# A change to a kernel

A Trainium2 kernel in raw Bass. Each change is traced through the code before it is run; then its result is given, and at the end why.

## The inputs

The reference program's inputs, by name, type and shape:

~~~text
L0_attn_x: float32 [16, 256, 128]
L0_attn_w_attn: float32 [128, 384]
L0_attn_b_attn: float32 [384]
L0_attn_w_proj: float32 [128, 128]
L0_attn_b_proj: float32 [128]
L0_ffn_router_w: float32 [128, 8]
L0_ffn_router_b: float32 [8]
L0_ffn_w1: float32 [8, 128, 1024]
L0_ffn_b1: float32 [8, 1024]
L0_ffn_w2: float32 [8, 512, 128]
L0_ffn_b2: float32 [8, 128]
L1_attn_Wq: float32 [128, 128]
L1_attn_Wk: float32 [128, 128]
L1_attn_Wv: float32 [128, 128]
L1_attn_Wo: float32 [128, 128]
L1_attn_gn_weight: float32 [128]
L1_attn_gn_bias: float32 [128]
L1_ffn_wqkv: float32 [2, 128, 1536]
L1_ffn_q_scale: float32 [2, 64]
L1_ffn_k_scale: float32 [2, 64]
L1_ffn_wo: float32 [2, 512, 128]
L1_ffn_ln_g: float32 [2, 128]
L1_ffn_ln_b: float32 [2, 128]
L1_ffn_w1: float32 [2, 128, 682]
L1_ffn_b1: float32 [2, 682]
L1_ffn_w2: float32 [2, 341, 128]
L1_ffn_b2: float32 [2, 128]
~~~

## The kernel

This version passes the check below. Parts that the changes do not touch are left out, as marked.

~~~python
import numpy as np
from contextlib import ExitStack
from dataclasses import dataclass
from typing import Callable
import concourse.bass as bass
from concourse import mybir
F32 = mybir.dt.float32
BF16 = mybir.dt.bfloat16
ACT = mybir.ActivationFunctionType
ALU = mybir.AluOpType
AX = mybir.AxisListType
P = 128
B, T = 16, 256
N = B * T
MASKED = -1e30
LH, LD, WIN = 8, 64, 64
# ... lines 17 to 21 left out
HCH = [(0, 128), (128, 128), (256, HID - 256)]
class Shared:
    pass
def ds(start, size):
    return bass.ds(start, size)
# ... lines 27 to 66 left out
def runs(u, total):
    return not isinstance(u, int) or 0 <= u < total
def is_first(u):
    return isinstance(u, int) and u == 0
def at_least(u, n):
    return not isinstance(u, int) or u >= n
def local_attention(nc, g, sem, room, layer, prev, turn=0, load_table=True, tail=None, head=None):
    U = B * CH
    S0, B0, H0 = turn * U, turn * B, turn * 16 * B
    wq, wo, tab = g.l1_wqkv[layer], g.l1_wo[layer], g.l1_tab[layer]
    qk_ps, qkT_ps, pt_ps, z_ps = g.bank[0], g.bank[1], g.bank[5], g.bank[7][:, 0:T]
    v_ps, ol = g.bank[2][:, 0:T], (g.bank[2][:, T:2 * T], g.bank[6][:, 0:T])
    s_ps, s_pair, ls = (g.bank[3], g.bank[4]), g.bank_pair3[:, :, 0:T], g.bank_pair3[:, :, T:T + 2]
    sq, t1, t2, t3, ss, lnn, rn, qk, v, hT = (room[x] for x in ("sq", "t1", "t2", "t3", "ss", "lnn", "rn", "qk", "v", "hT"))
    nm, rl, pr, pt, o0, oT = (room[x] for x in ("nm", "rl", "pr", "pt", "o0", "oT"))
# ... lines 82 to 84 left out
    scaled, turned, qk_ready, s_ready, nm_ready = sem("scaled"), sem("turned"), sem("qk_ready"), sem("s_ready"), sem("nm_ready")
    p_ready, rl_ready, normed, ptp_ready, pt_ready = sem("p_ready"), sem("rl_ready"), sem("normed"), sem("ptp_ready"), sem("pt_ready")
    vp_ready, v_ready, ol_ready, o0_ready, o_ready = sem("vp_ready"), sem("v_ready"), sem("ol_ready"), sem("o0_ready"), sem("o_ready")
    wo_ready, z_ready, masked = sem("wo_ready"), sem("z_ready"), sem("masked")
    mm = nc.tensor.matmul
    def tokens(x, b):
        return x[:, ds(b * T, T)] if not isinstance(b, int) else x[:, b * T:(b + 1) * T]
# ... lines 92 to 114 left out
    def tensor_body(pe, i, only=None):
# ... lines 116 to 231 left out
    def scalar_body(act, i, only=None):
        for s, b, k, j in steps(i):
# ... lines 234 to 267 left out
            if runs(u, U):
# ... lines 269 to 271 left out
                for h in range(2):
                    for t in range(2):
                        ins = act.activation(pr[:, j % 2, h, t * P:(t + 1) * P], s_ps[h][:, t * P:(t + 1) * P], ACT.Exp,
                                             bias=nm[:, j % 2, h, t:t + 1], accum_out=ls[:, h, t:t + 1])
# ... lines 276 to 287 left out
    def vector_body(dve, i, only=None):
# ... lines 289 to 341 left out
    def free(eng, bank):
        last = (rotated, qk_ready, o_ready, rl_ready, rl_ready, pt_ready, o_ready, z_ready)
# ... lines 344 to 349 left out
def constants():
# ... lines 351 to 367 left out
    by_tile = lambda m: m.reshape(2, P, LD).transpose(1, 0, 2)
# ... lines 369 to 377 left out
    up, down = gam ** pos[None].astype(np.float64) * r8, gam ** -pos[None].astype(np.float64)
# ... lines 379 to 385 left out
    f["ident32"] = eye
    seen = np.triu(np.ones((P, P)))
    f["tri_01"] = np.concatenate([seen, seen], 1)
# ... lines 389 to 395 stand in the diff
    f["block_of"] = np.tile(np.arange(BLOCKS), (P, 1))
    q, n = np.arange(P)[:, None], np.arange(P)[None]
    own_first = np.where((q < WIN) & (n >= WIN), P + q - n, q - n)
# ... lines 399 to 402 left out
def layer_norm(nc, g, sem, room, src, dst, center, mean, shift=False, gain=None, bias=None, load=None, prev=None, load_table=True, turn=0, shifted=0, gained=0, feed=None, banks=((0, 1, 2, 3), (4, 5)), within=None, then=None):
    W = 2 * T
# ... lines 405 to 408 left out
    S0, SH0, G0 = turn * U, shifted * U, gained * U
    sq, lnv, rstd = (room[x] for x in ("norm_sq", "norm_lnv", "norm_rstd"))
    h_zero, h_low, h_ready, c_ready, sq_ready = sem("h_zero"), sem("h_low"), sem("h_ready"), sem("c_ready"), sem("sq_ready")
    var_ready, ln_ready, r_ready, normed_ready, done = sem("var_ready"), sem("ln_ready"), sem("r_ready"), sem("normed_ready"), sem("done")
# ... lines 413 to 511 left out
        for (engine, at), ks in within["when"].items():
# ... lines 513 to 517 left out
        if bank in banks[0]:
            eng.wait_ge(normed_ready, S0 + U - NB + banks[0].index(bank) + 1)
        elif bank in banks[1]:
# ... lines 521 to 526 left out
def gated_ffn(nc, g, sem, room, layer, last, prev, turn=0, then=None):
    W = 2 * T
    U = N // W
    NC = len(HCH)
    S0 = turn * U
    w1, b1, w2, b2 = g.l1_w1[layer], g.l1_b1[layer], g.l1_w2[layer], g.l1_b2[layer]
    gl, y = room["gl"], room["y"]
    up_ready, gl_ready, y_ready, down_ready, z_ready, x_ready = (sem(x) for x in ("up_ready", "gl_ready", "y_ready", "down_ready", "z_ready", "x_ready"))
# ... lines 535 to 606 left out
        if bank in down_bank:
# ... lines 608 to 611 left out
def carve(space, shapes, at=0):
# ... lines 613 to 619 left out
def store(nc, g, x_out, stored, prev):
    W = 2 * T
# ... lines 622 to 627 left out
def layers(nc, g, begin, late, l0_tab, r1_tab, x_out, stored):
    W = 2 * T
    with ExitStack() as ctx:
# ... lines 631 to 637 left out
        def sb(name, shape, dt=F32):
            if name in scratch:
                return scratch[name]
            if name not in held:
                held[name] = ctx.enter_context(nc.sbuf_tensor(f"route_{name}", shape, dt))
            return held[name]
# ... lines 644 to 650 left out
        space = ctx.enter_context(nc.sbuf_tensor("space", [P, sum(int(np.prod(d)) for d in att.values())], F32))
# ... lines 652 to 654 left out
        scratch, at = carve(space, moe)
        g.moe_room = scratch["room"]
        norm_room, at = carve(space, norm)
        ss_room, at = carve(space, small, at)
        assert at <= end
        ss_room.update(carve(space, dict(pr=[4, 2, TRI]))[0])
        behind, at = carve(g.big_rest, {**norm, "gl": [len(HCH), W]})
# ... lines 662 to 701 left out
def project_residual(nc, g, sem, w, bias, banks, prev, turn):
    W = 2 * T
    S0 = turn * (N // W)
    out_ready, x_ready = sem("out_ready"), sem("x_ready")
# ... lines 706 to 723 left out
        if bank in banks:
# ... lines 725 to 731 left out
def small_head_softmax(nc, g, sem, room, w, tab, bias, prev, room_free):
    U = B * EACH
    SLOTS = 4
    head_ps, ol = g.bank[0], g.bank[1][:, 0:T]
    s_ps = ((g.bank[2], g.bank[3]), (g.bank[4], g.bank[5]))
    s_pair = (g.bank_pair2, g.bank_pair4)
    pt_ps = (g.bank[6], g.bank[7])
    hT, xb, turn, qk, qz, vm, nm, ls, rl, pr = (room[x] for x in ("hT", "xb", "turn", "qk", "qz", "vm", "nm", "ls", "rl", "pr"))
# ... lines 740 to 744 left out
     s_ready, nm_ready, p_ready, rl_ready, normed, pt_ready, pt_low, pt_high, pv_ready, out_ready) = (sem(x) for x in names)
    mm = nc.tensor.matmul
    def tokens(x, b):
        return x[:, ds(b * T, T)] if not isinstance(b, int) else x[:, b * T:(b + 1) * T]
# ... lines 749 to 757 left out
    def tensor(pe):
# ... lines 759 to 775 left out
        def body(i):
            for s, b, k, e in steps(i):
                if runs(s, U):
                    jj, bank = e // 2, s_ps[e % 2]
# ... lines 780 to 815 left out
                if e % 2 and runs(u, U):
                    kk, ee = place(k, e, 5)
                    jj = ee // 2
# ... lines 819 to 826 left out
                    for q0, col, n, kt in ((0, 0, T, 0), (P, T, P, 1)):
                        for q in range(4):
                            cs = slice(32 * q, 32 * q + 32)
# ... lines 830 to 872 left out
    def scalar(act):
        act.wait_ge(v_zero, 1)
        def biased(b):
# ... lines 876 to 878 left out
            for n in range(2):
                cs = slice(n * T, (n + 1) * T)
# ... lines 881 to 891 left out
        def body(i):
            for s, b, k, e in steps(i):
                u = s - 1
                if runs(u, U):
# ... lines 896 to 899 left out
                    for t, (c0, c1) in enumerate(((0, P), (P, TRI))):
                        for h in range(2):
                            ins = act.activation(pr[:, ee % SLOTS, h, c0:c1], s_ps[ee % 2][h][:, c0:c1], ACT.Exp,
                                                 bias=nm[:, ee % 2, t, h:h + 1], accum_out=ls[:, ee % 2, t, h:h + 1])
# ... lines 904 to 922 left out
    def vector(dve):
# ... lines 924 to 938 left out
        def body(i):
            for s, b, k, e in steps(i):
                if runs(s, U):
# ... lines 942 to 945 left out
                    dve.tensor_reduce(nm[:, e % 2, 1, :], s_pair[e % 2][:, :, P:TRI], AX.X, ALU.max, negate=True).then_inc(nm_ready, 1)
                u = s - 1
                if runs(u, U):
                    kk, ee = place(k, e, 1)
                    dve.wait_ge(p_ready, u + 1)
# ... lines 951 to 954 left out
                if runs(u, U):
                    kk, ee = place(k, e, 3)
                    dve.wait_ge(pt_ready, u + 1)
                    if at_least(u, 4):
                        dve.wait_ge(pv_ready, 4 * of(b, e, 3) + ee // 2 - 1)
# ... lines 960 to 974 left out
        for jj in range(4):
            queries(0, 0, jj)
        rounds(dve, 1, B // 2 - 1, 2, body)
    def there(eng, s):
        eng.wait_ge(out_ready, 2 * s + 2)
    def free(eng, bank):
        last = ((turned, B), (out_ready, B), (p_ready, U), (p_ready, U), (p_ready, U), (p_ready, U), (pt_low, U), (pt_high, U))
        eng.wait_ge(*last[bank])
    return Stage(sync=nothing, tensor=tensor, scalar=scalar, vector=vector, gpsimd=gpsimd, there=there, free=free)
def retention(nc, g, sem, room, w, tab, prev, room_free):
# ... lines 985 to 998 stand in the diff
    def steps(i):
        for k in range(2):
            for r in range(ROUNDS):
                yield 2 * (2 * i + k) + r, 2 * i + k, k, r
    def tensor(pe):
        def project(b):
            if at_least(b, 1):
                pe.wait_ge(turned, b)
# ... lines 1007 to 1014 left out
        def values(b):
# ... lines 1016 to 1018 left out
            if at_least(b, 1):
                pe.wait_ge(st_ready, b)
# ... lines 1021 to 1023 left out
        def keys_by_token(b, k):
            pe.wait_ge(qk_ready, b + 1)
            pe.wait_ge(v_ready, b + 1)
            nc.tensor.transpose(kt_ps, qk[:, k, T:T + P], g.ident32).then_inc(ktp_ready, 1)
        def state(b):
            pe.wait_ge(kt_ready, b + 1)
            mm(st_ps, kt[:, :], vn[:, :], start=True, stop=True).then_inc(stp_ready, 1)
        def body(i):
            for s, b, k, r in steps(i):
                if r == 0 and runs(b, B):
                    keys_by_token(b, k)
                if runs(b, B):
                    pe.wait_ge(kz_ready, 4 * b + 2 * r + 2)
                    if is_first(s):
                        for bank in range(3, 7):
# ... lines 1039 to 1044 stand in the diff
                            for q in range(4):
                                rs = slice(32 * q, 32 * q + 32)
                                ins = mm(s_ps[q][:, cs], kz[rs, k, 2 * r + jl, t * P:(t + 1) * P], qk[rs, k, t * P:(t + 1) * P],
                                         start=(jl == 0 and t == 0), stop=(jl == 1 and t == 1), skip_group_check=True)
                    ins.then_inc(s_ready, 1)
                if r == 1 and runs(b + 1, B):
                    values(b + 1)
# ... lines 1052 to 1057 stand in the diff
                            prev.free(pe, (2, 7)[bb])
                        if at_least(bb, 2):
                            pe.wait_ge(out_ready, bb - 1)
                    for jl in range(2):
                        jj = 2 * rr + jl
                        for t in range(2):
                            for q in range(4):
                                ins = mm(ol[kk][32 * q:32 * q + 32, t * P:(t + 1) * P], vm[:, kk, t, jj * P + 32 * q:jj * P + 32 * q + 32],
                                         pr[:, rr, jl, q, t * P:(t + 1) * P], start=(jj == 0 and t == 0), stop=False, skip_group_check=True)
                        ins.then_inc(pv_ready, 1)
                    if rr == 1:
                        pe.wait_ge(st_ready, bb + 1)
                        mm(ol[kk][:, P:T], st[:, kk, :], qk[:, kk, P:T], start=False, stop=True, skip_group_check=True).then_inc(ol_ready, 1)
# ... lines 1071 to 1078 left out
    def gpsimd(pool):
        def carry(b):
# ... lines 1081 to 1086 left out
            pool.tensor_copy(hT[:, :], tokens(g.hn, b)).then_inc(h_ready, 1)
            pool.wait_ge(h_ready, b + 1)
        def rotate(b, k):
            pool.wait_ge(turned, b + 1)
            pool.tensor_tensor(t2[:, :], turn[:, :], tab[:, 1, :], ALU.mult).then_inc(t2_ready, 1)
            pool.wait_ge(t2_ready, b + 1)
            if at_least(b, 2):
# ... lines 1094 to 1105 stand in the diff
        carry(0)
        rotate(0, 0)
        rounds(pool, 1, B // 2 - 1, 1, body)
    def scalar(act):
        def values(b, k):
            act.wait_ge(vp_ready, b + 1)
            if at_least(b, 2):
                act.wait_ge(pv_ready, 4 * (b - 1))
            for t in range(2):
                dst = vm[:, k, t, :].rearrange("p (j x) -> p j x", j=4)[:, :, 0:P].rearrange("p j (g y) -> p j g y", g=4)[:, :, :, 0:SD]
                src = v_ps[:, t * P:(t + 1) * P].rearrange("p (g j d) -> p j g d", g=4, j=4)
                act.activation(dst, src, ACT.Copy)
            act.activation(vn[:, :], v_ps[:, 0:P], ACT.Copy).then_inc(v_ready, 1)
        def keys(b, k, jj):
            act.wait_ge(qk_ready, b + 1)
            if at_least(b, 2):
                act.wait_ge(s_ready, ROUNDS * (b - 1))
            act.activation(kz[:, k, jj, :], qk[:, k, T:2 * T], ACT.Copy, scale=g.own8[:, jj:jj + 1]).then_inc(kz_ready, 1)
        def keys_by_token(b):
            act.wait_ge(ktp_ready, b + 1)
# ... lines 1126 to 1144 stand in the diff
            keys(0, 0, jj)
        rounds(act, 1, B // 2 - 1, 2, body)
    def vector(dve):
        def rotate(b):
# ... lines 1149 to 1151 left out
            dve.tensor_tensor(t1[:, :], head_ps, tab[:, 0, :], ALU.mult)
            dve.stream_shuffle(turn[:, :], head_ps, [lane ^ 4 for lane in range(32)]).then_inc(turned, 1)
        def state(b, k):
            dve.wait_ge(stp_ready, b + 1)
            if at_least(b, 2):
                dve.wait_ge(ol_ready, b - 1)
            dve.scalar_tensor_tensor(st[:, k, :], st_ps, float(SD), g.head_mean, ALU.mult, ALU.mult).then_inc(st_ready, 1)
        def body(i):
            for s, b, k, r in steps(i):
                if runs(b, B):
                    dve.wait_ge(s_ready, s + 1)
# ... lines 1163 to 1169 stand in the diff
                    rotate(b + 2)
        rotate(0)
        rotate(1)
        rounds(dve, 1, B // 2 - 1, 2, body)
# ... lines 1174 to 1180 stand in the diff
TILES = N // P
BLOCKS = TILES + EX - 1
def norm_and_route(nc, g, sem, sb, turn, begin=None, feed=None):
    W = 2 * T
    U = N // W
    PER = W // P
    NB = 3
    GROUPS = ((0, 1), (1, 2), (2, 4), (4, 6), (6, 8))
    LAST = len(GROUPS) - 1
    CHUNK = 8
# ... lines 1191 to 1193 left out
    S0, G0, ONE = (turn - 1) * U, (turn - 1) * len(GROUPS), turn - 1
# ... lines 1195 to 1197 left out
    logit, score = sb("logit", [P, MOST, EX]), sb("score", [P, MOST, EX])
    top, top2 = sb("top", [P, MOST]), sb("top2", [P, MOST])
    onehot = sb("onehot", [P, TILES, EX], BF16)
    count = sb("count", [P, MOST, EX])
    taken = sb("taken", [P, len(GROUPS) + 1, EX])
    added = sb("added", [P, EX])
    total = sb("total", [P, TILES, EX])
    pos, low, whole, high = sb("pos", [P, TILES]), sb("low", [P, TILES]), sb("whole", [P, TILES]), sb("high", [P, TILES])
    whole_i, full_i = sb("whole_i", [P, TILES], I32), sb("full_i", [P, EX], I32)
# ... lines 1207 to 1225 stand in the diff
    def sync(sp):
        if begin is not None:
            loads(sp)
        rows = g.rows.rearrange("(p t) c -> p t c", t=TILES)
        for u in range(U):
            sp.wait_ge(xt_ready, S0 + u + 1)
            sp.dma_start(rows[:, PER * u:PER * (u + 1), :], xt[:, PER * u:PER * (u + 1), :]).then_inc(g.rows_stored, 16)
    def tensor(pe):
        mm = nc.tensor.matmul
        for s in range(U + 5):
            if s < U:
# ... lines 1237 to 1246 left out
                mm(cb[s % NB], g.center, part(g.x, s), start=True, stop=True).then_inc(c_ready, 1)
            u = s - 1
            if 0 <= u < U:
# ... lines 1250 to 1254 left out
                mm(vb[u % 2], g.mean, sq[:, u % 4, :], start=True, stop=True).then_inc(var_ready, 1)
            u = s - 3
            if 0 <= u < U:
# ... lines 1258 to 1273 left out
                for k in range(PER):
                    t = PER * u + k
                    at = t - PER * GROUPS[n][0]
# ... lines 1277 to 1279 left out
            if n is not None:
                t0, t1 = (PER * u for u in GROUPS[n])
                k = t1 - t0
                if n == LAST:
                    pe.wait_ge(taken_ready, G0 + LAST + 1)
                    mm(count_ps, g.ones, taken[:, LAST + 1, :], start=True, stop=True, skip_group_check=True).then_inc(count_ready, 1)
                pe.wait_ge(onehot_ready, G0 + n + 1)
                if n >= 1:
                    pe.wait_ge(taken_ready, G0 + n)
                    pe.wait_ge(rank_read, G0 + n)
                mm(rank_ps[:, 0:k, :], g.ones, taken[:, n, :].unsqueeze(1).to_broadcast([P, k, EX]), start=True, stop=False, skip_group_check=True)
                mm(rank_ps[:, 0:k, :], g.before, onehot[:, t0:t1, :], start=False, stop=False, skip_group_check=True)
                for d in range(1, k):
                    ins = mm(rank_ps[:, d:k, :], g.ones16, onehot[:, t0:t1 - d, :], start=False, stop=(d == k - 1), skip_group_check=True)
# ... lines 1294 to 1302 stand in the diff
            act.preload_act_table_set(LN_EXP)
        for s in range(U + 4):
            u = s - 4
            if u >= 0:
                act.wait_ge(xt_ps, S0 + u + 1)
                act.activation(xt[:, PER * u:PER * (u + 1), :].rearrange("p t c -> p (t c)"), xt_bank, ACT.Copy).then_inc(xt_ready, 1)
            u = s - 2
            if 0 <= u < U:
# ... lines 1311 to 1313 left out
                act.activation(lnv[:, u % 2, :], vb[u % 2], ACT.Ln, bias=g.tiny[:, 2:3]).then_inc(ln_ready, 1)
# ... lines 1315 to 1318 left out
                act.activation(sq[:, s % 4, :], cb[s % NB], ACT.Square).then_inc(sq_ready, 1)
            if 0 <= u < U:
                act.wait_ge(ln_ready, S0 + u + 1)
# ... lines 1322 to 1327 stand in the diff
            links[0] += 1
            ins.then_inc(step, 1)
            dve.wait_ge(step, links[0])
        def choose(n):
            u0, u1 = GROUPS[n]
            t0, t1 = PER * u0, PER * u1
            k = t1 - t0
            each = lambda x: x.unsqueeze(1).to_broadcast([P, k, EX])
            one = lambda x: x.unsqueeze(2).to_broadcast([P, k, EX])
            lg, sc = logit[:, 0:k, :], score[:, 0:k, :]
            dve.wait_ge(logits_ready, S0 + u1)
            dve.tensor_tensor(lg, lg_ps[:, 0:k, :], each(g.router_b), ALU.add).then_inc(logged, 1)
# ... lines 1340 to 1344 left out
            dve.tensor_tensor(onehot[:, t0:t1, :], sc, one(top2[:, 0:k]), ALU.is_equal).then_inc(onehot_ready, 1)
            link(dve.tensor_tensor(count[:, 0:k, :], sc, one(top2[:, 0:k]), ALU.is_equal))
            link(dve.reduce_sum(added[:, :], count[:, 0:k, :].rearrange("p t e -> p e t"), AX.X))
            dve.tensor_tensor(taken[:, n + 1, :], taken[:, n, :], added[:, :], ALU.add).then_inc(taken_ready, 1)
            dve.wait_ge(taken_ready, G0 + n + 1)
        def place(n):
            t0, t1 = (PER * u for u in GROUPS[n])
            k = t1 - t0
            dve.wait_ge(rank_ready, G0 + n + 1)
            dve.wait_ge(onehot_ready, G0 + n + 1)
            dve.tensor_tensor(total[:, 0:k, :], rank_ps[:, 0:k, :], onehot[:, t0:t1, :], ALU.mult).then_inc(rank_read, 1)
            dve.wait_ge(rank_read, G0 + n + 1)
# ... lines 1357 to 1360 left out
            dve.scalar_tensor_tensor(low[:, t0:t1], whole[:, t0:t1], -float(P), pos[:, t0:t1], ALU.mult, ALU.add).then_inc(low_ready, 1)
        def first_blocks():
            dve.wait_ge(count_ready, ONE + 1)
# ... lines 1364 to 1372 left out
        for s in range(U + 5):
# ... lines 1374 to 1377 left out
            if 0 <= u < U:
                dve.wait_ge(r_ready, S0 + u + 1)
                dve.tensor_tensor(part(g.hn, u), cb[u % NB], rstd[:, u % 4, :], ALU.mult).then_inc(normed_ready, 1)
            if s == 2:
                rest_there(dve)
                link(dve.memset(taken[:, 0, :], 0.0))
            n = ends_with.get(s - 4)
            if n is not None:
                if n == LAST:
                    first_blocks()
                place(n)
# ... lines 1389 to 1413 stand in the diff
        eng.wait_ge(ids_ready, ONE + 1)
    def aimed(eng):
        eng.wait_ge(targets_ready, ONE + 1)
    return Stage(sync=sync, tensor=tensor, scalar=scalar, vector=vector, gpsimd=gpsimd, there=there, free=None), listed, aimed
def experts(nc, g, sem, turn, prev, listed, aimed):
    WC = FH // P
    U = N // (2 * T)
    UP, DOWN = 2 * FH + 2 * WC, FH + P
    DEEP, LAG = 4, 7
    S0 = (turn - 1) * BLOCKS
    sizes_of = (("xb", DEEP * P), ("xT", 2 * P), ("sg", 2 * FH), ("y", 2 * FH), ("out", DEEP * P))
    room, at = {}, 0
    for name, n in sizes_of:
        room[name] = g.moe_room[:, at:at + n].rearrange("p (k c) -> p k c", k=DEEP if name in ("xb", "out") else 2)
        at += n
    xb, xT, sg, y, out = (room[name] for name, n in sizes_of)
    xb_ready = [sem(f"xb_ready{k}") for k in range(DEEP)]
    stored = g.scattered
# ... lines 1432 to 1439 stand in the diff
        return stored[k], 16 * (in_turn[k] * (turn - 1) + u // DEEP + 1)
    def expert_of(eng, u):
        return eng.value_load(g.block_expert[0:1, u:u + 1], min_val=0, max_val=EX - 1)
    def gpsimd(pool):
        listed(pool)
        pool.wait_ge(g.rows_stored, 16 * U * turn)
        for s in range(BLOCKS + LAG):
            if s < BLOCKS:
                if s >= DEEP:
                    pool.wait_ge(xT_ps, S0 + s - DEEP + 1)
                pool.indirect_dma_start(out=xb[:, s % DEEP, :], out_offset=None, in_=g.rows,
                                        in_offset=bass.IndirectOffsetOnAxis(ap=g.ids[:, s:s + 1], axis=0)).then_inc(xb_ready[s % DEEP], 16)
            u = s - LAG
            if u >= 0:
                if u == 0:
                    aimed(pool)
                pool.wait_ge(out_ready, S0 + u + 1)
                pool.indirect_dma_start(out=g.token_y, out_offset=bass.IndirectOffsetOnAxis(ap=g.targets[:, u:u + 1], axis=0),
# ... lines 1458 to 1466 stand in the diff
            if s < BLOCKS:
                pe.wait_ge(xb_ready[s % DEEP], 16 * (in_turn[s % DEEP] * (turn - 1) + s // DEEP + 1))
                if s >= 1:
                    pe.wait_ge(xT_ready, S0 + s)
                nc.tensor.transpose(g.bank[0][:, 0:P], xb[:, s % DEEP, :], g.ident32).then_inc(xT_ps, 1)
            u, m = s - 1, (s - 1) % 2
            if 0 <= u < BLOCKS:
                pe.wait_ge(up_staged, S0 + u + 1)
# ... lines 1475 to 1484 stand in the diff
                pe.wait_ge(y_ready, S0 + u + 1)
                if u >= 2:
                    pe.wait_ge(out_ready, S0 + u - 1)
                for c in range(WC):
# ... lines 1489 to 1518 stand in the diff
        prev.there(dve, 0)
        for s in range(BLOCKS + 3):
            u, m = s - 3, (s - 3) % 2
            if u >= 0:
# ... lines 1523 to 1525 left out
                dve.tensor_tensor(out[:, u % DEEP, :], down_ps[m][:, 0:P], w_down[m][:, FH:DOWN], ALU.add).then_inc(out_ready, 1)
            u, m = s - 1, (s - 1) % 2
            if 0 <= u < BLOCKS:
                e = expert_of(dve, u)
                if u >= 2:
                    dve.wait_ge(out_ready, S0 + u - 1)
                dve.tensor_copy(w_down[m], g.l0_w2[:, ds(e * DOWN, DOWN)]).then_inc(down_staged, 1)
                dve.wait_ge(sg_ready, S0 + u + 1)
# ... lines 1534 to 1540 stand in the diff
            eng.wait_ge(*scattered(u))
    return Stage(sync=nothing, tensor=tensor, scalar=scalar, vector=vector, gpsimd=gpsimd, there=there, free=None)
def collect(nc, g, sem, turn, prev):
    Q = TILES // 4
    S0 = (turn - 1) * Q
    banks = (6, 7)
    yt = g.z[:, :].rearrange("p (t c) -> p t c", t=TILES)
    turned, x_ready = sem("turned"), sem("x_ready")
# ... lines 1549 to 1553 left out
    def tensor(pe, q):
# ... lines 1555 to 1559 left out
        ins.then_inc(turned, 1)
    def vector(dve, q):
        dve.wait_ge(turned, S0 + q + 1)
        x = g.x[:, q * 4 * P:(q + 1) * 4 * P]
        dve.scalar_tensor_tensor(x, g.bank[banks[q % 2]], 0.5, x, ALU.mult, ALU.add).then_inc(x_ready, 1)
# ... lines 1565 to 1567 left out
        if bank in banks:
# ... lines 1569 to 1575 left out
def split_columns(t, sizes):
    out, at = {}, 0
# ... lines 1578 to 1585 left out
def program(nc, x_in, common_in, early_in, late_in, const_in, const16_in, x_out):
    f, b = constants()
    f, b = ({k: v.shape[1] for k, v in c.items()} for c in (f, b))
    with ExitStack() as ctx:
        def sb(name, shape, dt=F32):
            return ctx.enter_context(nc.sbuf_tensor(name, shape, dt))
# ... lines 1592 to 1594 left out
        c32, c16 = split_columns(cf, f), split_columns(cb, b)
# ... lines 1596 to 1600 left out
        g.tiny = c32["tiny"]
        g.l1_base = c32["l1_base"]
        g.l0_tab = c32["l0_tab"]
        g.r1_tab = c32["r1_tab"]
        g.head_center = c32["head_center"]
        g.head_mean = c32["head_mean"]
        g.before, g.ones16 = c16["before"], c16["ones16"]
        g.ident32 = c32["ident32"]
# ... lines 1609 to 1615 stand in the diff
        g.below8 = c32["below8"].rearrange("p (a b) -> p a b", a=EX)
        g.ident = c16["ident"]
        g.tri_q = c16["tri_q"]
# ... lines 1619 to 1621 left out
        g.l0_w1 = w["l0_w1"]
# ... lines 1623 to 1637 left out
        g.l1_b1 = w["l1_b1"]
        g.l1_w2 = w["l1_w2"]
        g.l1_b2 = w["l1_b2"]
# ... lines 1641 to 1647 stand in the diff
        tabs = sb("tabs", [P, 2, 2, 2 * T])
        l0_tab, r1_tab = (x.rearrange("p (a n) -> p a n", a=2) for x in (g.l0_tab, g.r1_tab))
        base = g.l1_base.rearrange("p (a t n d) -> p a t n d", a=2, t=2, n=2)
# ... lines 1651 to 1665 left out
        def first_loads(sp):
            sp.dma_start(cf[:, 0:HEAD], const_in[:, 0:HEAD]).then_inc(head_there, 16)
            for q in range(4):
                sp.dma_start(g.x[:, q * N // 4:(q + 1) * N // 4], x_in[:, q * N // 4:(q + 1) * N // 4]).then_inc(x_there[q], 16)
# ... lines 1670 to 1680 left out
        def scaled_tabs(pool):
            pool.wait_ge(g.early_there, 16)
            for l in range(2):
                for a in range(2):
                    for n in range(2):
                        at = ((l * 2 + a) * 2 + n) * LD
# ... lines 1687 to 1725 left out
        wl.append(np.stack([m.reshape(P, CH, P) for m in (q, k, v)], 1).reshape(P, -1))
# ... lines 1727 to 1741 left out
    for name, keys in (("common", COMMON), ("early", EARLY), ("late", LATE)):
# ... lines 1743 to 1757 left out
~~~

## The check

Each version is built for the chip and then run in the instruction-level simulator with its race detector on. The run must end, and the outputs must be finite and agree with the reference within bounds. A version can fail by a data race, a semaphore race, a deadlock, NaN or inf, wrong values, a read of memory that it has not written, or a refusal by the build. The simulator fills memory that was never written with NaN and refuses most reads of bytes that still belong to an earlier tile.

## Change 1, to the kernel above

~~~diff
--- before.py
+++ after.py
@@ -389,7 +389,8 @@
     f["own8"] = (ch[:, None] % 32 // SD == np.arange(4)[None]).astype(np.float32)
     b["tri_q"] = (1 - seen.T) * MASKED
     f["spare"] = N + 1 + np.arange(BLOCKS)[None] * P + np.arange(P)[:, None]
-    f["id_of"] = 1 + np.arange(P)[:, None] * TILES + np.arange(TILES)[None]
+    f["row_of"] = np.arange(P)[:, None] * TILES
+    f["tile_of"] = np.tile(1 + np.arange(TILES), (P, 1))
     f["row_in_block"] = np.tile(np.arange(P), (P, 1))
     f["below8"] = np.tile((np.arange(EX)[None] < np.arange(EX)[:, None]).reshape(1, -1), (P, 1))
     f["down8"] = np.tile(8.0 - np.arange(8), (P, 1))
@@ -985,14 +986,14 @@
     ROUNDS = 2
     head_ps, side_ps = g.bank[0], g.bank[1]
     v_ps, kt_ps, st_ps = side_ps[:, 0:T], side_ps[:, T:T + P], side_ps[:, T + P:2 * T]
-    s_ps = g.bank[3:7]
+    s_ps, s_ps_last = g.bank[3:7], g.bank[6]
     ol = (g.bank[2], g.bank[7])
     hT, turn, qk, kz, vm, vn, kt, st, t1, t2 = (room[x] for x in ("hT", "turn", "qk", "kz", "vm", "vn", "kt", "st", "t1", "t2"))
     pr = g.z[:, :].rearrange("p (r j q n) -> p r j q n", r=ROUNDS, j=2, q=4)
     names = ("v_zero", "h_ready", "proj_ready", "vp_ready", "v_ready", "turned", "t2_ready", "qk_ready", "kz_ready", "ktp_ready", "kt_ready",
-             "stp_ready", "st_ready", "s_ready", "p_ready", "pv_ready", "ol_ready", "out_ready")
+             "stp_ready", "st_ready", "s_ready", "p_ready", "last_there", "p_last", "pv_ready", "ol_ready", "out_ready")
     (v_zero, h_ready, proj_ready, vp_ready, v_ready, turned, t2_ready, qk_ready, kz_ready, ktp_ready, kt_ready,
-     stp_ready, st_ready, s_ready, p_ready, pv_ready, ol_ready, out_ready) = (sem(x) for x in names)
+     stp_ready, st_ready, s_ready, p_ready, last_there, p_last, pv_ready, ol_ready, out_ready) = (sem(x) for x in names)
     mm = nc.tensor.matmul
     def tokens(x, b):
         return x[:, ds(b * T, T)] if not isinstance(b, int) else x[:, b * T:(b + 1) * T]
@@ -1039,6 +1040,7 @@
                             prev.free(pe, bank)
                     if at_least(s, 1):
                         pe.wait_ge(p_ready, 2 * s)
+                        pe.wait_ge(last_there, s)
                     for jl in range(2):
                         for t in range(2):
                             cs = slice(jl * T + t * P, jl * T + (t + 1) * P)
@@ -1052,6 +1054,7 @@
                 bb, kk, rr = (b, k, 0) if r else (b - 1, 1 - k, 1)
                 if runs(bb, B):
                     pe.wait_ge(p_ready, 2 * s)
+                    pe.wait_ge(p_last, s)
                     if rr == 0:
                         pe.wait_ge(v_ready, bb + 1)
                         if isinstance(bb, int) and bb < 2:
@@ -1094,12 +1097,22 @@
                 pool.wait_ge(ol_ready, b - 1)
             pool.tensor_tensor(qk[:, k, :], t1[:, :], t2[:, :], ALU.add).then_inc(qk_ready, 1)
             pool.wait_ge(qk_ready, b + 1)
+        def last_group(s, r):
+            pool.wait_ge(last_there, s + 1)
+            x = pr[:, r, :, 3, :]
+            pool.tensor_tensor(x, x, g.tri_01.unsqueeze(1).to_broadcast([P, 2, T]), ALU.mult).then_inc(p_last, 1)
+            pool.wait_ge(p_last, s + 1)
         def body(i):
             for k in range(2):
                 b = 2 * i + k
                 if runs(b + 1, B):
                     carry(b + 1)
+                if runs(b, B):
+                    last_group(2 * b, 0)
+                if runs(b + 1, B):
                     rotate(b + 1, 1 - k)
+                if runs(b, B):
+                    last_group(2 * b + 1, 1)
         room_free(pool)
         pool.memset(vm, 0.0).then_inc(v_zero, 1)
         pool.wait_ge(v_zero, 1)
@@ -1126,19 +1139,24 @@
             if at_least(b, 1):
                 act.wait_ge(stp_ready, b)
             act.activation(kt[:, :], kt_ps, ACT.Copy).then_inc(kt_ready, 1)
+        def last_group(s, r):
+            act.wait_ge(s_ready, s + 1)
+            if at_least(s, 2):
+                act.wait_ge(pv_ready, 2 * (s - 1))
+            act.activation(pr[:, r, :, 3, :], s_ps_last.rearrange("p (j n) -> p j n", j=2), ACT.Copy).then_inc(last_there, 1)
         def body(i):
             for s, b, k, r in steps(i):
-                if r == 0:
-                    if runs(b, B):
-                        keys_by_token(b)
-                    if runs(b - 1, B):
-                        act.wait_ge(ol_ready, b)
-                        act.activation(tokens(g.hn, b - 1), ol[1 - k][:, 0:T], ACT.Copy).then_inc(out_ready, 1)
-                    if runs(b + 1, B):
-                        for jj in range(4):
-                            keys(b + 1, 1 - k, jj)
+                if r == 0 and runs(b, B):
+                    keys_by_token(b)
+                if runs(b, B):
+                    last_group(s, r)
+                if r == 0 and runs(b - 1, B):
+                    act.wait_ge(ol_ready, b)
+                    act.activation(tokens(g.hn, b - 1), ol[1 - k][:, 0:T], ACT.Copy).then_inc(out_ready, 1)
                 if r == 1 and runs(b + 1, B):
                     values(b + 1, 1 - k)
+                    for jj in range(4):
+                        keys(b + 1, 1 - k, jj)
         act.wait_ge(v_zero, 1)
         values(0, 0)
         for jj in range(4):
@@ -1163,7 +1181,7 @@
                     if at_least(s, 2):
                         dve.wait_ge(pv_ready, 2 * (s - 1))
                     for jl in range(2):
-                        dve.tensor_tensor(pr[:, r, jl, :, :], g.bank_quad3[:, :, jl * T:(jl + 1) * T], g.tri_01.unsqueeze(1).to_broadcast([P, 4, T]), ALU.mult).then_inc(p_ready, 1)
+                        dve.tensor_tensor(pr[:, r, jl, 0:3, :], g.bank_trio3[:, :, jl * T:(jl + 1) * T], g.tri_01.unsqueeze(1).to_broadcast([P, 3, T]), ALU.mult).then_inc(p_ready, 1)
                 if r == 0 and runs(b, B):
                     state(b, k)
                 if r == 1 and runs(b + 2, B):
@@ -1174,7 +1192,7 @@
     def there(eng, s):
         eng.wait_ge(out_ready, 2 * s + 2)
     def free(eng, bank):
-        last = {0: (turned, B), 1: (st_ready, B), 2: (out_ready, B), 7: (out_ready, B)}
+        last = {0: (turned, B), 1: (st_ready, B), 2: (out_ready, B), 6: (last_there, 2 * B), 7: (out_ready, B)}
         eng.wait_ge(*last.get(bank, (p_ready, 4 * B)))
     return Stage(sync=nothing, tensor=tensor, scalar=scalar, vector=vector, gpsimd=gpsimd, there=there, free=free)
 EX, FH = 8, 512
@@ -1207,19 +1225,19 @@
     full, below = sb("full", [P, EX]), sb("below", [P, EX, EX])
     begins, ends = sb("begins", [P, EX]), sb("ends", [P, EX])
     owner, owned = sb("owner", [P, BLOCKS, EX]), sb("owned", [P, BLOCKS])
-    in_block = sb("in_block", [P, TILES, BLOCKS])
-    empty = sb("empty", [P, BLOCKS])
+    in_block, counted = sb("in_block", [P, TILES, BLOCKS], BF16), sb("counted", [P, TILES, 2, BLOCKS], BF16)
+    found, empty = sb("found", [P, BLOCKS]), sb("empty", [P, BLOCKS])
     xt = g.moe_room[:, 0:TILES * P].rearrange("p (t c) -> p t c", c=P)
-    in_row = g.hn[:, :].rearrange("p (t r) -> p t r", r=P)
+    in_row = g.hn[:, 0:N // 2].bitcast(BF16).rearrange("p (t r) -> p t r", r=P)
     names = ("c_ready", "sq_ready", "var_ready", "ln_ready", "r_ready", "normed_ready", "xt_ps", "xt_ready", "logits_ready", "logged",
-             "onehot_ready", "taken_ready", "rank_ready", "rank_read", "low_ready", "row_ready", "count_ready", "in_block_ready", "ids_ps",
+             "onehot_ready", "taken_ready", "rank_ready", "rank_read", "low_ready", "row_ready", "count_ready", "in_block_ready", "by_row", "by_tile", "ids_ps",
              "step", "table_ready", "ids_ready", "targets_ready")
     (c_ready, sq_ready, var_ready, ln_ready, r_ready, normed_ready, xt_ps, xt_ready, logits_ready, logged,
-     onehot_ready, taken_ready, rank_ready, rank_read, low_ready, row_ready, count_ready, in_block_ready, ids_ps,
+     onehot_ready, taken_ready, rank_ready, rank_read, low_ready, row_ready, count_ready, in_block_ready, by_row, by_tile, ids_ps,
      step, table_ready, ids_ready, targets_ready) = (sem(x) for x in names)
     cb, vb = g.bank[0:NB], g.bank[NB:NB + 2]
     lg_ps, rank_ps = (g.bank[k][:, 0:MOST * EX].rearrange("p (t e) -> p t e", e=EX) for k in (5, 6))
-    count_ps, id_ps = g.bank[5][:, 0:EX], g.bank[5][:, 0:BLOCKS]
+    count_ps, id_ps = g.bank[5][:, 0:EX], g.bank[5][:, 0:2 * BLOCKS].rearrange("p (a s) -> p a s", a=2)
     xt_bank = g.bank[7]
     def part(x, s):
         return x[:, s * W:(s + 1) * W]
@@ -1294,9 +1312,11 @@
                 ins.then_inc(rank_ready, 1)
         for t in range(TILES):
             if t % CHUNK == 0:
-                pe.wait_ge(in_block_ready, ONE * (TILES // CHUNK) + t // CHUNK + 1)
-            pe.wait_ge(row_ready, ONE * TILES + t + 1)
-            ins = mm(id_ps, in_row[:, t, :], in_block[:, t, :], start=(t == 0), stop=(t == TILES - 1), skip_group_check=True)
+                pe.wait_ge(by_row, ONE * (TILES // CHUNK) + t // CHUNK + 1)
+                pe.wait_ge(by_tile, ONE * (TILES // CHUNK) + t // CHUNK + 1)
+            if t % PER == 0:
+                pe.wait_ge(row_ready, S0 + t // PER + 1)
+            ins = mm(id_ps, in_row[:, t, :], counted[:, t, :, :], start=(t == 0), stop=(t == TILES - 1), skip_group_check=True)
         ins.then_inc(ids_ps, 1)
     def scalar(act):
         if begin is not None:
@@ -1322,6 +1342,10 @@
                 if u >= 4:
                     act.wait_ge(normed_ready, S0 + u - 3)
                 act.activation(rstd[:, u % 4, :], lnv[:, u % 2, :], ACT.Exp, scale=-0.5).then_inc(r_ready, 1)
+        for c in range(TILES // CHUNK):
+            act.wait_ge(in_block_ready, ONE * (TILES // CHUNK) + c + 1)
+            ts = slice(c * CHUNK, (c + 1) * CHUNK)
+            act.activation(counted[:, ts, 0, :], in_block[:, ts, :], ACT.Copy, scale=g.row_of[:, 0:1]).then_inc(by_row, 1)
     def vector(dve):
         links = g.route_links
         def link(ins):
@@ -1389,25 +1413,31 @@
             if ends_with.get(s - 3) is not None:
                 choose(ends_with[s - 3])
         link(dve.tensor_tensor(high[:, :], high[:, :], whole[:, :], ALU.add))
-        for t in range(0, TILES, CHUNK):
-            dve.tensor_tensor(in_block[:, t:t + CHUNK, :], g.block_of.unsqueeze(1).to_broadcast([P, CHUNK, BLOCKS]),
-                              high[:, t:t + CHUNK].unsqueeze(2).to_broadcast([P, CHUNK, BLOCKS]), ALU.is_equal).then_inc(in_block_ready, 1)
+        for c in range(TILES // CHUNK):
+            ts = slice(c * CHUNK, (c + 1) * CHUNK)
+            dve.tensor_tensor(in_block[:, ts, :], g.block_of.unsqueeze(1).to_broadcast([P, CHUNK, BLOCKS]),
+                              high[:, ts].unsqueeze(2).to_broadcast([P, CHUNK, BLOCKS]), ALU.is_equal).then_inc(in_block_ready, 1)
+            dve.wait_ge(in_block_ready, ONE * (TILES // CHUNK) + c + 1)
+            dve.tensor_tensor(counted[:, ts, 1, :], in_block[:, ts, :], g.tile_of[:, ts].unsqueeze(2).to_broadcast([P, CHUNK, BLOCKS]), ALU.mult).then_inc(by_tile, 1)
         link(dve.tensor_tensor(owner[:, :, :], g.block_of.unsqueeze(2).to_broadcast([P, BLOCKS, EX]),
                                ends[:, :].unsqueeze(1).to_broadcast([P, BLOCKS, EX]), ALU.is_ge))
         link(dve.reduce_sum(owned[:, :], owner[:, :, :], AX.X))
         link(dve.tensor_scalar(owned[:, :], owned[:, :], float(EX - 1), None, ALU.min))
         dve.tensor_copy(g.block_expert[:, :], owned[:, :]).then_inc(table_ready, 1)
         dve.wait_ge(ids_ps, ONE + 1)
-        dve.tensor_scalar(g.ids[:, :], id_ps, -1.0, 0.0, ALU.add, ALU.max).then_inc(ids_ready, 1)
-        link(dve.scalar_tensor_tensor(empty[:, :], id_ps, 0.0, g.spare, ALU.is_equal, ALU.mult))
-        dve.scalar_tensor_tensor(g.targets[:, :], id_ps, -1.0, empty[:, :], ALU.add, ALU.add).then_inc(targets_ready, 1)
+        link(dve.reduce_sum(found[:, :], id_ps.rearrange("p a s -> p s a"), AX.X))
+        dve.tensor_scalar(g.ids[:, :], found[:, :], -1.0, 0.0, ALU.add, ALU.max).then_inc(ids_ready, 1)
+        link(dve.scalar_tensor_tensor(empty[:, :], found[:, :], 0.0, g.spare, ALU.is_equal, ALU.mult))
+        dve.scalar_tensor_tensor(g.targets[:, :], found[:, :], -1.0, empty[:, :], ALU.add, ALU.add).then_inc(targets_ready, 1)
     def gpsimd(pool):
         rest_there(pool)
         for n, (u0, u1) in enumerate(GROUPS):
             pool.wait_ge(low_ready, G0 + n + 1)
             pool.wait_ge(logits_ready, S0 + u1)
-            for t in range(PER * u0, PER * u1):
-                pool.tensor_scalar(in_row[:, t, :], g.row_in_block, low[:, t:t + 1], g.id_of[:, t:t + 1], ALU.is_equal, ALU.mult).then_inc(row_ready, 1)
+            for u in range(u0, u1):
+                ts = slice(PER * u, PER * (u + 1))
+                pool.tensor_tensor(in_row[:, ts, :], g.row_in_block.unsqueeze(1).to_broadcast([P, PER, P]),
+                                   low[:, ts].unsqueeze(2).to_broadcast([P, PER, P]), ALU.is_equal).then_inc(row_ready, 1)
     def there(eng, s):
         eng.wait_ge(table_ready, ONE + 1)
     def listed(eng):
@@ -1432,8 +1462,8 @@
     in_turn = [len(range(k, BLOCKS, DEEP)) for k in range(DEEP)]
     names = ("xT_ps", "xT_ready", "up_staged", "down_staged", "g_ready", "a_ready", "sg_ready", "y_ready", "down_ready", "out_ready")
     xT_ps, xT_ready, up_staged, down_staged, g_ready, a_ready, sg_ready, y_ready, down_ready, out_ready = (sem(x) for x in names)
-    w_up = [g.z[:, k * UP:(k + 1) * UP] for k in range(2)]
-    w_down = [g.z[:, 2 * UP + k * DOWN:2 * UP + (k + 1) * DOWN] for k in range(2)]
+    w_up = [g.z[:, k * UP:(k + 1) * UP] for k in range(3)]
+    w_down = [g.hn[:, N // 2 + k * DOWN:N // 2 + (k + 1) * DOWN] for k in range(2)]
     a_ps, g_ps, down_ps = (g.bank[1], g.bank[3]), (g.bank[2], g.bank[4]), (g.bank[6], g.bank[7])
     def scattered(u):
         k = u % DEEP
@@ -1458,9 +1488,9 @@
                                         in_=out[:, u % DEEP, :], in_offset=None).then_inc(stored[u % DEEP], 16)
     def tensor(pe):
         mm = nc.tensor.matmul
-        def up(bank, m, first):
+        def up(bank, u, first):
             for c in range(WC):
-                ins = mm(bank[:, c * P:(c + 1) * P], w_up[m][:, first + c * P:first + (c + 1) * P], xT[:, m, :],
+                ins = mm(bank[:, c * P:(c + 1) * P], w_up[u % 3][:, first + c * P:first + (c + 1) * P], xT[:, u % 2, :],
                          start=(c == 0), stop=(c == WC - 1), skip_group_check=True)
             return ins
         for s in range(BLOCKS + 2):
@@ -1475,10 +1505,10 @@
                 pe.wait_ge(xT_ready, S0 + u + 1)
                 if u >= 2:
                     pe.wait_ge(sg_ready, S0 + u - 1)
-                up(g_ps[m], m, FH).then_inc(g_ready, 1)
+                up(g_ps[m], u, FH).then_inc(g_ready, 1)
                 if u >= 2:
                     pe.wait_ge(y_ready, S0 + u - 1)
-                up(a_ps[m], m, 0).then_inc(a_ready, 1)
+                up(a_ps[m], u, 0).then_inc(a_ready, 1)
             u, m = s - 2, s % 2
             if u >= 0:
                 pe.wait_ge(down_staged, S0 + u + 1)
@@ -1489,30 +1519,33 @@
                     ins = mm(down_ps[m][:, 0:P], y[:, m, c * P:(c + 1) * P], w_down[m][:, c * P:(c + 1) * P], start=(c == 0), stop=(c == WC - 1))
                 ins.then_inc(down_ready, 1)
     def scalar(act):
+        def stage(s):
+            e = expert_of(act, s)
+            if s >= 3:
+                act.wait_ge(y_ready, S0 + s - 2)
+            act.activation(w_up[s % 3], g.l0_w1[:, ds(e * UP, UP)], ACT.Copy).then_inc(up_staged, 1)
         prev.there(act, 0)
         if turn == 1:
             act.wait_ge(g.early_there, 16)
+        stage(0)
         for s in range(BLOCKS + 1):
             if s < BLOCKS:
-                e = expert_of(act, s)
-                if s >= 2:
-                    act.wait_ge(y_ready, S0 + s - 1)
-                act.activation(w_up[s % 2], g.l0_w1[:, ds(e * UP, UP)], ACT.Copy).then_inc(up_staged, 1)
                 act.wait_ge(xT_ps, S0 + s + 1)
                 if s >= 2:
                     act.wait_ge(a_ready, S0 + s - 1)
                 act.activation(xT[:, s % 2, :], g.bank[0][:, 0:P], ACT.Copy).then_inc(xT_ready, 1)
             u, m = s - 1, (s - 1) % 2
             if u >= 0:
-                if u < BLOCKS:
-                    act.wait_ge(up_staged, S0 + u + 1)
+                act.wait_ge(up_staged, S0 + u + 1)
                 act.wait_ge(g_ready, S0 + u + 1)
                 if u >= 2:
                     act.wait_ge(y_ready, S0 + u - 1)
                 for c in range(WC):
                     at = 2 * FH + WC + c
-                    ins = act.activation(sg[:, m, c * P:(c + 1) * P], g_ps[m][:, c * P:(c + 1) * P], ACT.Sigmoid, bias=w_up[m][:, at:at + 1])
+                    ins = act.activation(sg[:, m, c * P:(c + 1) * P], g_ps[m][:, c * P:(c + 1) * P], ACT.Sigmoid, bias=w_up[u % 3][:, at:at + 1])
                 ins.then_inc(sg_ready, 1)
+            if s + 1 < BLOCKS:
+                stage(s + 1)
     def vector(dve):
         if turn == 1:
             dve.wait_ge(g.early_there, 16)
@@ -1534,7 +1567,7 @@
                 dve.wait_ge(a_ready, S0 + u + 1)
                 for c in range(WC):
                     cs = slice(c * P, (c + 1) * P)
-                    ins = dve.scalar_tensor_tensor(y[:, m, cs], a_ps[m][:, cs], w_up[m][:, 2 * FH + c:2 * FH + c + 1], sg[:, m, cs], ALU.add, ALU.mult)
+                    ins = dve.scalar_tensor_tensor(y[:, m, cs], a_ps[m][:, cs], w_up[u % 3][:, 2 * FH + c:2 * FH + c + 1], sg[:, m, cs], ALU.add, ALU.mult)
                 ins.then_inc(y_ready, 1)
     def there(eng, s):
         for u in range(BLOCKS - DEEP, BLOCKS):
@@ -1609,7 +1642,8 @@
         g.tri_01 = c32["tri_01"]
         g.down8 = c32["down8"]
         g.own8 = c32["own8"]
-        g.id_of = c32["id_of"]
+        g.row_of = c32["row_of"]
+        g.tile_of = c32["tile_of"]
         g.spare = c32["spare"]
         g.block_of = c32["block_of"]
         g.row_in_block = c32["row_in_block"]
@@ -1641,7 +1675,7 @@
         psum = ctx.enter_context(nc.psum_tensor("psum", [P, 8, 512], F32))
         g.bank = [psum[:, k, :] for k in range(8)]
         g.bank_pair2, g.bank_pair3, g.bank_pair4 = (psum[:, k:k + 2, :] for k in range(2, 5))
-        g.bank_quad3 = psum[:, 3:7, :]
+        g.bank_trio3 = psum[:, 3:6, :]
         g.x, g.z, g.hn = sb("x", [P, N]), sb("z", [P, N]), sb("hn", [P, N])
         g.block_expert = sb("block_expert", [P, BLOCKS], mybir.dt.int32)
         g.ids, g.targets = sb("ids", [P, BLOCKS], mybir.dt.uint32), sb("targets", [P, BLOCKS], mybir.dt.uint32)
~~~

### Trace

1. The hunks, in order.
   - Constants: `id_of` (32 columns) becomes `row_of` (1) and `tile_of` (32).
   - Retention: `s_ps_last` = bank 6; new semaphores `last_there`, `p_last`; PE gains two waits; Pool gains `last_group`; ACT gains `last_group`, and `keys` moves from r=0 to r=1; DVE masks three groups through `bank_trio3`; `free` for bank 6.
   - Routing: `in_block` bf16, new `counted`, `found`; `in_row` becomes bf16 in the first half of `g.hn`; new `by_row`, `by_tile`; `id_ps` has two planes.
   - Experts: `w_up` three deep in `g.z`, `w_down` in the second half of `g.hn`; ACT staging moved to the end of a trip.
   - Program: names for constants and `bank_trio3`.

2. Constant arithmetic. The old id was 1 + 32p + t. The new one is 32p from `row_of` plus 1 + t from `tile_of`. In bf16, 32p is at most 4064 = 127·32, seven significant bits, exact; 1..32 is exact. The one-hot sums go into fp32 PSUM, and `reduce_sum` over `a` adds the planes. The ids are the same.

3. Score bank 6. At step s, PE writes banks 3..6 after `p_ready` ≥ 2s and `last_there` ≥ s. DVE now reads `psum[:, 3:6, :]`, banks 3, 4, 5, twice per step. ACT reads bank 6 once per step and increments `last_there`. At s=5, PE waits for 10 and 5, which is every read of step 4. Both readers start from `s_ready` ≥ s+1, so no two engines meet in a bank.

4. Buffer `pr`. Its size is 2·2·4·256 = 4096 columns, all of `g.z`. ACT writes `pr[:, r, :, 3, :]` after `pv_ready` ≥ 2(s-1). The increment sits inside the `jl` loop, two per step, so steps 0..s-2 are read. Pool then masks in place after `last_there` ≥ s+1, an SBUF-only operation, and `tri_01` is [P, 256] broadcast to [P, 2, 256]. PE's product at step s takes step s-1 and waits `p_last` ≥ s. For s=2 the product is (b=0, rr=1), and `p_last` 2 covers steps 0 and 1. Pool runs b=0..15 with two groups each, 32 in all, equal to `free`'s 2·B for `last_there`.

5. Could the in-order ACT queue cycle with PE? ACT at s=2b: `keys_by_token(b)`, `last_group(2b)`, output of b-1. The group needs scores of step 2b, which PE issues before the product giving `ol_ready` b. That product needs `p_last` 2b, from the group of step 2b-1, already copied. ACT at s=2b+1: group, `values(b+1)`, then keys. Values needs `vp_ready` b+2 from PE's step 2b+1 after its scores; keys needs `qk_ready` b+2 from Pool's `rotate(b+1)`, which stands after Pool's `carry(b+1)` and group 2b, ahead of group 2b+1. PE needs `kz_ready` 4(b+1)+2 at step 2b+2, after all of these. No cycle.

6. Could Pool cycle? `carry(b+2)` now follows group 2b+1, which needs the scores of PE step 2b+1. The PE lines that call `project` are left out. The printed DVE twin, `if r == 1 and runs(b + 2, B)` or its equivalent before `rotate(b + 2)`, belongs to r=1, and PE's `values(b + 1)` is at r=1 after the scores. `carry(2)` waits for group 1, scores of step 1 and `last_there` 2, and the scores are earlier on PE than `values(2)`. The printed lines show no cycle; this remains the uncertain place.

7. Moved `keys`. The wait `s_ready` ≥ 2b for batch b+1 still protects the slot of b-1. Four increments per batch remain, matching 4b+2r+2. The tail trip at b=16 only writes the output of 15. ACT's first write into `g.z` follows `s_ready`, which depends on PE, DVE's `turned` and Pool's `qk_ready`, so earlier users are past.

8. Routing alias. `in_row` is 32·128 bf16 = 8192 bytes = fp32 columns 0..2047. Unit u covers columns 256u..256u+255, inside normalized unit u//2. Pool waits `logits_ready` ≥ S0+u1, and the old code overwrote all of units up to u1 on that wait. The new range is a subset, so each unit's readers are as far past as before.

9. Routing counts. `row_ready`: 1+1+2+2+2 = 8 per turn, and PE waits S0 + t//4 + 1, at most S0+8. `in_block_ready`, `by_row`, `by_tile`: four chunks per turn, offset ONE·4. DVE waits on its own `in_block_ready` before multiplying. ACT reads `row_of` after `in_block_ready`, which follows DVE's `rest_there`. For turn 2, DVE rewrites `in_block` only after `ids_ps`, which required `by_row`. Both matmul operands are bf16; the output is 78 columns of bank 5. `count_ps` in that bank was read by DVE before any `by_tile`.

10. Operands. DVE with fp32 and bf16 inputs appears in `place` with `rank_ps` and `onehot`. ACT Copy with a [P,1] scale appears in `keys`. Odd 78-byte planes are legal, since the Trainium skill (SBUF) requires only element alignment. Pool's comparison stays in SBUF. `found` is linked before its readers, so the VectorE page's stale same-engine read does not arise.

11. Space. `in_block` drops from 4992 to 2496 bytes, `counted` adds 4992, `found` 156: about 2.6 KiB more. The total cannot be formed. Four more semaphores are small growth.

12. Experts memory. UP = 1032, three slots end at 3096 of 4096. DOWN = 640, slots span `hn` 2048..3327, clear of `in_row`. DVE first writes them after `ids_ps`, which follows all PE reads of `hn`. Slot reuse waits `out_ready` ≥ S0+u-1, after down matmul u-2 and its bias read. Pool waits every `out_ready` before its last scatter, so the next layer's data-dependent writers follow.

13. Experts staging. `stage(3)` reuses slot 0 after `y_ready` ≥ S0+1, that is y(0), which follows g, a and the sigmoid of block 0. In trip s=2, after sigmoid(1), `stage(3)` waits y(0); DVE makes it in its trip 1 from a(0) and sg(0), both earlier. Middle, s=20: `stage(21)` waits y(18), DVE trip 19, needing down(16). Last: `stage(38)` in trip 37 waits y(35). `xT` reuse still has `a_ready`, and DVE's bias read is ordered through `sg_ready`.

14. Weighing. No certain fault appears. The riskiest new accesses are Pool's in-place mask of `pr`, closed by `last_there` before and `pe.wait_ge(p_last, s)` after, and the Pool queue order, whose PE counterpart is partly left out. The forecast is a pass.

Verdict before the run: it passes the check (chance of passing: 83 in 100).

### Result

The version was refused by the build.

~~~text
AssertionError: tensor_tensor on nc.gpsimd: is_equal with in0 dt.float32, in1 dt.float32 and out dt.bfloat16 has no Pool-engine datapath: with a floating-point out the Pool engine runs only pow, or add, subtract and mult on floating-point inputs (neuron-cc: NCC_IBIR766 "the Pool engine only supports pow/add/subtract/mult for float TensorTensor", or NCC_IXCG966 / NCC_IXCG083 when in0 is a 32- or 64-bit integer); use nc.vector.tensor_tensor
  line 695, in layers: in_one_block(nc, stages)
  line 63, in in_one_block: @block.gpsimd
  line 66, in _: st.gpsimd(pool)
  line 1439, in gpsimd: pool.tensor_tensor(in_row[:, ts, :], g.row_in_block.unsqueeze(1).to_broadcast([P, PER, P]),
~~~

## Trying a fix

The message refuses `pool.tensor_tensor` at line 1439: `is_equal` with `dt.float32` inputs and a `dt.bfloat16` output. For a floating-point output the Pool engine's TensorTensor runs only pow, add, subtract and mult. The change set this off by replacing 32 `pool.tensor_scalar` comparisons, which took `low[:, t:t+1]` as a scalar, by eight four-tile `tensor_tensor` comparisons. Step 10 checked only that the comparison stays in SBUF. A repair has to supply the same bf16 one-hot rows in a form that its engine runs. One `tensor_scalar` per tile does so and leaves the work on Pool; a move to VectorE would change the division of work. With one increment per tile, PE's per-unit wait must count `PER` of them. The other printed Pool `tensor_tensor` calls use `mult` or `add`, which the message allows.

~~~diff
--- before.py
+++ after.py
@@ -1316,5 +1316,5 @@
                 pe.wait_ge(by_tile, ONE * (TILES // CHUNK) + t // CHUNK + 1)
             if t % PER == 0:
-                pe.wait_ge(row_ready, S0 + t // PER + 1)
+                pe.wait_ge(row_ready, PER * (S0 + t // PER + 1))
             ins = mm(id_ps, in_row[:, t, :], counted[:, t, :, :], start=(t == 0), stop=(t == TILES - 1), skip_group_check=True)
         ins.then_inc(ids_ps, 1)
@@ -1435,8 +1435,6 @@
             pool.wait_ge(low_ready, G0 + n + 1)
             pool.wait_ge(logits_ready, S0 + u1)
-            for u in range(u0, u1):
-                ts = slice(PER * u, PER * (u + 1))
-                pool.tensor_tensor(in_row[:, ts, :], g.row_in_block.unsqueeze(1).to_broadcast([P, PER, P]),
-                                   low[:, ts].unsqueeze(2).to_broadcast([P, PER, P]), ALU.is_equal).then_inc(row_ready, 1)
+            for t in range(PER * u0, PER * u1):
+                pool.tensor_scalar(in_row[:, t, :], g.row_in_block, low[:, t:t + 1], None, ALU.is_equal).then_inc(row_ready, 1)
     def there(eng, s):
         eng.wait_ge(table_ready, ONE + 1)
~~~

The passing kernel already ran `tensor_scalar` with `is_equal` and a per-partition scalar on Pool, so the operation should build; the bf16 output and the missing second operation are new. Each turn gives 32 increments, and PE waits for 4, 8, up to 32 beyond the offset `PER * S0`, so every unit is complete before its first product. No space is added. Later code that the refusal hid, and Pool's queue order in retention, remain the risk; a pass is likelier than not. Chance of passing: 76 in 100.

The patched version passed the check.

The run confirms the cause: with one `pool.tensor_scalar` per tile the version builds and passes the check, though the patched version was not run on a chip. The patch cures the fault, since the refused form is gone and the bf16 rows stay the same. It gives up the one broadcast instruction and one increment per unit; PE still waits once per unit. No other printed Pool line needs mending.

## Why change 1 failed

What decides is the engine's list of operations for one instruction form with its dtypes; the rule comes from the build's message. No count or order of events enters into it, because the assertion is raised while `st.gpsimd(pool)` emits the instruction. Before the change, Pool made the same comparison as a `tensor_scalar` with per-partition scalars and a float32 output, a form that the check accepted.

On a chip. The build refuses this version, so no program exists and nothing reaches a chip.

The trace in hindsight. Step 10 went wrong. Its whole test of this line was "Pool's comparison stays in SBUF", which settles the memory and leaves out the operation and the dtypes. It took for granted that a comparison that Pool runs as `pool.tensor_scalar` stays legal as `pool.tensor_tensor`. The diff shows both forms: the `low` operand changes from a [P, 1] scalar to a broadcast tensor, and the output from float32 to bfloat16. By the message, a float32 output would be refused in the new form too. Asking which operations Pool runs in the new form, with those dtypes, was the missing test. The same step cites `rank_ps` and `onehot` on DVE, which says nothing about Pool.

Step 1 sets out to list the hunks, but its routing entry leaves out the change of Pool's comparison from `tensor_scalar` to `tensor_tensor`. Step 8 placed the output, and step 9 counted the `row_ready` increments, of an instruction that cannot be built. Eight increments per turn was the right count for the change as written; the patched version has 32, and its wait is scaled by `PER`. Step 14 ranked the mask of `pr` and the Pool queue order as riskiest and never weighed the comparison, so its forecast of a pass was wrong; the patched version keeps both and passed.

To carry over. When a change brings a new instruction form to the Pool engine, such as a broadcast `tensor_tensor` in place of a per-tile `tensor_scalar`, check the new form's operation and its input and output dtypes against what Pool runs for that form, besides checking that its operands stay out of PSUM.
